# A change to a kernel

A Trainium2 kernel in raw Bass. Each change is traced through the code before it is run; then its result is given, and at the end why.

## The inputs

From the reference program:

~~~python
kernel_name = 'mk_cond_resid_d4_seqx_r8_717b29'
~~~

The reference program's inputs, by name, type and shape:

~~~text
x: float32 [32, 32, 512]
itok_B_0_15: int32 [32]
itok_B_0_2: int32 [32]
itok_B_3_7: int32 [32]
itok_Bx16_0_63: int32 [32, 16]
itok_B_207_1644: int32 [32]
L0_cond_weights: float32 [16, 32, 32]
L1_cond_W: float32 [512, 512]
L1_cond_lora_A: float32 [5, 512, 32]
L1_cond_lora_B_w: float32 [512, 32]
L2_cond_weight: float32 [8, 512, 512]
L3_cond_Wq: float32 [4096, 512]
L3_cond_Wk: float32 [1024, 512]
L3_cond_Wv: float32 [1024, 512]
L3_cond_Wo: float32 [512, 4096]
L3_cond_q_norm_w: float32 [128]
L3_cond_k_norm_w: float32 [128]
L3_cond_k_cache: float32 [64, 32, 8, 128]
L3_cond_v_cache: float32 [64, 32, 8, 128]
~~~

## The kernel

This version passes the check below. Parts that the changes do not touch are left out, as marked.

~~~python
from contextlib import ExitStack
import concourse.bass as bass
import numpy as np
from concourse import mybir
F32 = mybir.dt.float32
F32R = mybir.dt.float32r
I32 = mybir.dt.int32
ALU = mybir.AluOpType
ACT = mybir.ActivationFunctionType
AX_X = mybir.AxisListType.X
P = 128
BANK = 512
B, S, H = 32, 32, 512
TOK = B * S
TT = TOK // P
BT = P // S
KC = H // P
NS0 = 16
NL, R = 5, 32
LR = NL * R
NE = 8
D, HQ, HK = 128, 32, 8
REP = HQ // HK
QW = REP * D
WE = QW + 2 * D
QK = QW + D
PAGES, PS, NPP = 64, 32, 16
L = NPP * PS
KEYS = L + S
NCH = L // P
PPT = P // PS
QS = REP * S
ST = QS + S
THETA, EPS = 10000.0, 1e-6
SCALE = float(1.0 / np.sqrt(D))
HALF = D // 2
MASKED = 1e30
# ... lines 38 to 43 stand in the diff
class Bench:
    def __init__(self, nc, ctx, prefix):
        self.nc, self.ctx, self.prefix = nc, ctx, prefix
    def sb(self, name, shape, dt=F32):
        return self.ctx.enter_context(self.nc.sbuf_tensor(f"{self.prefix}_{name}", shape, dt))
    def psum(self, name, shape):
        return self.ctx.enter_context(self.nc.psum_tensor(f"{self.prefix}_{name}", shape, F32))
    def sem(self, name):
        return self.ctx.enter_context(self.nc.semaphore(f"{self.prefix}_{name}"))
def three_pass(pe, out, w_hi, w_lo, x_hi, x_lo, first, last):
    pe.matmul(out, w_lo, x_hi, start=first, stop=False)
    pe.matmul(out, w_hi, x_lo, start=False, stop=False)
    return pe.matmul(out, w_hi, x_hi, start=False, stop=last)
def stage_rope(nc, inp, tabs):
    with ExitStack() as ctx:
# ... lines 59 to 63 left out
        len_i = m.sb("len_i", [P, B], I32)
# ... lines 65 to 78 left out
        with nc.Block() as block:
            @block.sync
# ... lines 81 to 85 left out
            @block.gpsimd
            def _(pool):
                nc.gpsimd.iota(pos_i[:], pattern=[[0, 1]], base=0, channel_multiplier=1).then_inc(iota_done, 1)
            @block.vector
            def _(dve):
# ... lines 91 to 97 left out
                link(v.tensor_scalar(row_i[:], pos_i[:], S - 1, None, ALU.bitwise_and))
                link(v.tensor_copy(base[:], row_i[:]))
                dve.wait_ge(landed, 16 * 4)
                for b in range(BT):
                    r = slice(b * S, (b + 1) * S)
# ... lines 103 to 109 left out
                for k, (quarter, phase) in enumerate(((0.0, 0.0), (0.25, 0.5 * np.pi))):
# ... lines 111 to 114 left out
                    link(v.tensor_scalar(turns[:], turns[:], MAGIC, None, ALU.subtract))
# ... lines 116 to 120 left out
                for c, s, i in ((cq, sq, 0), (ck, sk, 1)):
                    for t in range(TT):
                        lo, hi = slice(0, HALF), slice(HALF, D)
# ... lines 124 to 127 left out
            @block.scalar
# ... lines 129 to 133 left out
def stage_layers(nc, inp, ident, xT_hi, xT_lo, x3_d):
    with ExitStack() as ctx:
# ... lines 136 to 138 left out
        idx = m.sb("idx", [1, 2, B], I32)
# ... lines 140 to 148 left out
        lab_i = m.sb("lab_i", [P, B], I32)
# ... lines 150 to 155 left out
        XM = BT * (P + S)
        x2m = m.sb("x2m", [P, 2, KC, XM])
        ps = [m.psum(f"ps{i}", [P, BANK]) for i in range(8)]
# ... lines 159 to 191 left out
        pos_of = {u: i for i, u in enumerate(uses)}
        splits = [u for u in uses if u[0] in ("W1T", "x1T", "x3T")]
        split_no = {u: i + 1 for i, u in enumerate(splits)}
# ... lines 195 to 203 left out
        with nc.Block() as block:
            @block.sync
# ... lines 206 to 224 left out
            def _(pool):
                nc.gpsimd.memset(w0[:], 0.0).then_inc(w0_zero, 1)
                nc.gpsimd.memset(ident[:], 0.0).then_inc(ident_made, 1)
# ... lines 228 to 234 left out
            def _(pe):
# ... lines 236 to 238 left out
                for n, u in enumerate(uses):
# ... lines 240 to 243 left out
                    if kind == "L0":
                        if i == 0:
                            pe.wait_ge(x_in, 16)
                            pe.wait_ge(w0_in, 16 * B)
# ... lines 248 to 253 left out
                    elif kind == "BwT":
                        pe.wait_ge(bw_rep, 1)
                        for o in range(KC):
                            src = bw_r[:, o, 0:P] if i == 0 else bw_r[:, o, P:LR]
# ... lines 258 to 307 left out
            def _(act):
                act.wait_ge(idx_in, 32)
                act.wait_ge(w0_zero, 1)
                for b in range(B):
                    s = act.value_load(idx[0:1, 0, b:b + 1], min_val=0, max_val=NS0 - 1)
                    t, r = b // BT, slice((b % BT) * S, (b % BT + 1) * S)
                    act.dma_start(w0[r, t, r], inp["L0_cond_weights"][bass.ds(s, 1)].rearrange("a c d -> (a c) d")).then_inc(w0_in, 16)
                for i, u in enumerate(uses):
                    bank, kind, j = ps[i % 8], *u
                    if u in split_no:
                        act.wait_ge(written, i + 1)
                        if kind == "W1T":
                            dst = w1_hi[:, j, :]
                            src = bank[:]
                        else:
# ... lines 323 to 325 left out
                            src = bank[:].rearrange("p (k t) -> p k t", k=KC)
                        act.activation(dst, src, ACT.Copy).then_inc(split_hi, 1)
                    elif kind == "BwT":
                        act.wait_ge(written, i + 1)
                        rows = P if j == 0 else R
                        act.activation(bw_t[0:rows, j, :], bank[0:rows, :], ACT.Copy).then_inc(bw_ready, 1)
                    elif kind == "W2T" and j % 2 == 0:
                        act.wait_ge(written, i + 1)
                        act.activation(w2t[:, j // KC, j % KC, :], bank[:], ACT.Copy).then_inc(w2_act, 1)
            @block.vector
            def _(dve):
# ... lines 337 to 347 left out
                v.tensor_tensor(a_lo[:], a_n[:], f32(a_hi[:]), ALU.subtract).then_inc(a_split, 1)
                dve.wait_ge(x_in, 16)
                for i, u in enumerate(uses):
# ... lines 351 to 356 left out
                    elif u in split_no:
                        dve.wait_ge(split_hi, split_no[u])
                        if kind == "W1T":
                            lo, hi, src = w1_lo[:, j, :], w1_hi[:, j, :], bank[:]
                        else:
                            t = slice(j * P, (j + 1) * P)
                            lo, hi, src = xT_lo[:, :, t], xT_hi[:, :, t], bank[:].rearrange("p (k t) -> p k t", k=KC)
                        v.tensor_tensor(lo, src, f32(hi), ALU.subtract).then_inc(split_lo, 1)
# ... lines 365 to 386 left out
def stage_project(nc, inp, ident, xT_hi, xT_lo, tabs, q_d, k_d, v_d, kt_d):
    N = HK * TT
    with ExitStack() as ctx:
# ... lines 390 to 406 left out
        ps = [m.psum(f"ps{i}", [P, 2 * BANK]) for i in range(2)]
# ... lines 408 to 423 left out
        turned = m.sem("turned")
# ... lines 425 to 433 left out
        UNROLL = 2 * TT
# ... lines 435 to 443 left out
        with nc.Block() as block:
            @block.sync
            def _(sp):
                def load_w(c, slot):
                    for w, rows, o in zip(w_dram, (QW, D, D), (0, REP, REP + 1)):
                        src = w.rearrange("(c o p) i -> c p o i", p=P, o=rows // P)[bass.ds(c, 1)]
                        sp.dma_start(wn[slot][:, o:o + rows // P, :],
                                     src.rearrange("a p o i -> (a p) o i")).then_inc(w_in[slot], 16)
                def load_k(t, slot):
                    src = k_rows.rearrange("(t p) c -> t p c", p=P)[bass.ds(t, 1)]
                    sp.dma_start(kn[slot][:], src.rearrange("a p c -> (a p) c")).then_inc(kn_in[slot], 16)
                sp.sem_inc(stage_free, 2)
                sp.sem_inc(kst_free, 2)
# ... lines 457 to 460 left out
                def body(it, j, tail):
                    n, c, t, slot = it * UNROLL + j, it * 2 + j // TT, j % TT, j // TT
                    if t == 0 and not tail:
                        sp.wait_ge(job_t, job_of(c, 0, False))
                        load_w(c + 2, slot)
                    sp.wait_ge(q_staged, n + 3)
                    tile = slice(t * BT, (t + 1) * BT)
                    sp.dma_start(q_d[tile, bass.ds(c, 1)].rearrange("b a d x -> d (b a) x"),
                                 qst[j % 2][:, :, 0:QS]).then_inc(stored, 16)
                    sp.dma_start(k_d[tile, :, bass.ds(c * S, S)].rearrange("b d x -> d b x"),
                                 qst[j % 2][:, :, QS:ST]).then_inc(stored, 16)
                    sp.wait_ge(v_staged, n + 1)
                    sp.dma_start(v_d[t, :, bass.ds(c * D, D)], vst[j % 4][:]).then_inc(stored, 16)
                    sp.wait_ge(stored, (n + 1) * 48)
                    sp.sem_inc(stage_free, 1)
                    if t >= TT - 2:
                        u = t % 2
                        k = c * 2 + u
                        last_head = tail and slot == 1
                        sp.wait_ge(job_act, job_of(c, WJ + u, last_head) + 1)
                        sp.wait_ge(job_dve, job_of(c, WJ + u, last_head) + 1)
                        dst = kt_d[bass.ds(k * PPT, PPT)].rearrange("g d x -> d g x")
                        sp.dma_start(dst, kst[u][:].rearrange("p g h t -> p g (h t)")).then_inc(k_stored, 16)
                        if not last_head:
                            load_k(k + 2, u)
                        sp.wait_ge(k_stored, (k + 1) * 16)
                        sp.sem_inc(kst_free, 1)
                loop(sp, body)
            @block.tensor
            def _(pe):
                def weight_job(g, slot):
                    for i in range(4):
                        k, o = (g, i) if g < KC else ((g - KC) * 2 + i // 2, REP + i % 2)
                        t = pe.transpose(pw[:, g % 2, i * P:(i + 1) * P], wn[slot][:, o, k * P:(k + 1) * P], ident[:])
                    t.then_inc(job_t, 1)
                def cache_job(slot):
                    for h in range(HK):
                        o = pw[:, h // 4, (h % 4) * P:(h % 4 + 1) * P]
                        t = pe.transpose(o, kn[slot][:, h * D:(h + 1) * D], ident[:])
                    t.then_inc(job_t, 1)
                def multiply(j):
                    t, slot = j % TT, j // TT % 2
                    tok = slice(t * P, (t + 1) * P)
                    for out, cols in ((ps[j % 2][:, 0:QW], slice(0, QW)), (ps[j % 2][:, QW:WE], slice(QW, WE))):
                        for k in range(KC):
                            last = three_pass(pe, out, xT_hi[:, k, tok], xT_lo[:, k, tok], wt_hi[slot][:, k, cols],
                                              wt_lo[slot][:, k, cols], k == 0, k == KC - 1)
# ... lines 508 to 516 left out
                def body(it, j, tail):
                    n, c, t, slot = it * UNROLL + j, it * 2 + j // TT, j % TT, j // TT
                    last_head = tail and slot == 1
                    if t >= WJ or not last_head:
                        pe.wait_ge(job_dve, job_of(c, t, last_head))
                        pe.wait_ge(job_act, job_of(c, t, last_head))
                        if t == 0:
                            pe.wait_ge(w_in[1 - slot], (it + 1 + slot) * 48)
                        if t < WJ:
                            weight_job(t, 1 - slot)
                        else:
                            pe.wait_ge(kn_in[t % 2], (c + 1) * 16)
                            cache_job(t % 2)
                    if not (tail and j >= UNROLL - 2):
                        pe.wait_ge(roped, n + 1)
                        pe.wait_ge(v_staged, n + 1)
                        multiply(j + 2)
                    pe.wait_ge(normed, n + 1)
                    pe.wait_ge(q_staged, n + 2)
                    for h in range(REP + 1):
                        o = pt[:, h * P:(h + 1) * P]
                        last = pe.transpose(o, qn[j % 2][:, h * P:(h + 1) * P], ident[:])
                    last.then_inc(turned, 1)
                loop(pe, body)
            def split_of(g, slot):
                if g < KC:
                    return wt_hi[slot][:, g, 0:QW], wt_lo[slot][:, g, 0:QW], pw[:, g, :] if g < 2 else pw[:, g % 2, :]
                k = slice((g - KC) * 2, (g - KC) * 2 + 2)
                return (wt_hi[slot][:, k, QW:WE], wt_lo[slot][:, k, QW:WE],
                        pw[:, g % 2, :].rearrange("p (k c) -> p k c", k=2))
            def keys_of(half, slot):
                return (kst[slot][:, :, half * 4:half * 4 + 4, :].rearrange("p g h t -> p h g t"),
                        pw[:, half, :].rearrange("p (h g t) -> p h g t", h=4, g=PPT))
            @block.scalar
            def _(act):
                act.sem_inc(q_staged, 2)
                for g in range(WJ):
                    hi, _, bank = split_of(g, 0)
                    act.wait_ge(job_t, g + 1)
                    act.activation(hi, bank, ACT.Copy).then_inc(job_act, 1)
                def squares(j, n):
                    act.wait_ge(mm_done, n + 1)
                    if not isinstance(n, int) or n >= 2:
                        act.wait_ge(reduced, n - 1)
                    act.activation(sq[j % 2][:, 0:QW], ps[j % 2][:, 0:QW], ACT.Square).then_inc(q_squared, 1)
                    act.wait_ge(k_roped, n + 1)
                    act.activation(sq[j % 2][:, QW:QK], ps[j % 2][:, QW:QK], ACT.Square).then_inc(squared, 1)
                    if not isinstance(n, int) or n >= 4:
                        act.wait_ge(stage_free, n - 1)
                    act.activation(vst[j % 4][:], ps[j % 2][:, QK:WE], ACT.Copy).then_inc(v_staged, 1)
                squares(0, 0)
                squares(1, 1)
                def body(it, j, tail):
                    n, c, t, slot = it * UNROLL + j, it * 2 + j // TT, j % TT, j // TT
                    last_head = tail and slot == 1
                    if t >= WJ or not last_head:
                        act.wait_ge(job_t, job_of(c, t, last_head) + 1)
                        if t < WJ:
                            hi, _, bank = split_of(t, 1 - slot)
                            act.activation(hi, bank, ACT.Copy).then_inc(job_act, 1)
                        else:
                            act.wait_ge(kst_free, c * 2 + t % 2 + 1)
                            dst, bank = keys_of(0, t % 2)
                            act.activation(dst, bank, ACT.Copy).then_inc(job_act, 1)
                    if not (tail and j >= UNROLL - 2):
                        squares(j + 2, n + 2)
                    act.wait_ge(turned, n + 1)
                    act.wait_ge(stage_free, n + 1)
                    q_src = pt[:, 0:QW].rearrange("p (h b t) -> p b h t", h=REP, b=BT)
                    k_src = pt[:, QW:QK].rearrange("p (b t) -> p b t", b=BT)
                    act.activation(qst[j % 2][:, :, 0:QS].rearrange("p b (h t) -> p b h t", h=REP), q_src, ACT.Copy)
                    act.activation(qst[j % 2][:, :, QS:ST], k_src, ACT.Copy).then_inc(q_staged, 1)
                loop(act, body)
            @block.vector
            def _(dve):
                v = nc.vector
                for g in range(WJ):
                    hi, lo, bank = split_of(g, 0)
                    dve.wait_ge(job_act, g + 1)
                    v.tensor_tensor(lo, bank, f32(hi), ALU.subtract).then_inc(job_dve, 1)
                def rope(j, n):
                    t, s = j % TT, j % 2
                    dve.wait_ge(mm_done, n + 1)
                    if not isinstance(n, int) or n >= 2:
                        dve.wait_ge(normed, n - 1)
                    q = ps[s][:, 0:QW].rearrange("p (h d) -> p h d", h=REP)
                    a = ta[s][:, 0:QW].rearrange("p (h d) -> p h d", h=REP)
                    b = tb[s][:, 0:QW].rearrange("p (h d) -> p h d", h=REP)
                    lo, hi = slice(0, HALF), slice(HALF, D)
                    k = ps[s][:, QW:QK]
# ... lines 607 to 617 left out
                def body(it, j, tail):
                    n, c, t, slot = it * UNROLL + j, it * 2 + j // TT, j % TT, j // TT
                    last_head = tail and slot == 1
                    if t >= WJ or not last_head:
                        if t < WJ:
                            hi, lo, bank = split_of(t, 1 - slot)
                            dve.wait_ge(job_act, job_of(c, t, last_head) + 1)
                            v.tensor_tensor(lo, bank, f32(hi), ALU.subtract).then_inc(job_dve, 1)
                        else:
                            dve.wait_ge(job_t, job_of(c, t, last_head) + 1)
                            dve.wait_ge(kst_free, c * 2 + t % 2 + 1)
                            dst, bank = keys_of(1, t % 2)
                            v.tensor_copy(dst, bank).then_inc(job_dve, 1)
                    if not (tail and j >= UNROLL - 2):
                        rope(j + 2, n + 2)
                loop(dve, body)
            @block.gpsimd
            def _(pool):
# ... lines 636 to 639 left out
                def body(it, j, tail):
                    n, s = it * UNROLL + j, j % 2
                    pool.wait_ge(roped, n + 1)
                    g.tensor_tensor(ta[s][:], ta[s][:], tb[s][:], ALU.add).then_inc(pool_step, 1)
                    pool.wait_ge(reduced, n + 1)
                    pool.wait_ge(q_staged, n + 1)
                    g.tensor_tensor(rs[s][:], ss[s][:], floor[:], ALU.add).then_inc(pool_step, 1)
                    pool.wait_ge(pool_step, n * 3 + 3)
                    g.tensor_tensor(rstd[s][:], rs[s][:], power[:], ALU.pow).then_inc(pool_step, 1)
                    pool.wait_ge(pool_step, n * 3 + 4)
                    r = rstd[s][:].rearrange("p (h a) -> p h a", a=1).broadcast_to([P, REP + 1, D])
                    rows = lambda x: x[s][:].rearrange("p (h d) -> p h d", h=REP + 1)
                    g.tensor_tensor(rows(qn), rows(ta), r, ALU.mult).then_inc(normed, 1)
                loop(pool, body)
def stage_attend(nc, inp, ident, q_d, k_d, v_d, kt_d, o_d):
    GROUP = 4
# ... lines 656 to 661 stand in the diff
        PA = (PG + 1) // 2
# ... lines 663 to 668 stand in the diff
        table = m.sb("table", [1, B * NPP], I32)
        len_i = m.sb("len_i", [P, B], I32)
        lens = m.sb("lens", [P, B])
        key_no = m.sb("key_no", [P, PAD])
        mask = [m.sb(f"mask{i}", [P, PAD]) for i in range(2)]
        neg = [m.sb(f"neg{i}", [P, PAD]) for i in range(2)]
        nmax = [m.sb(f"nmax{i}", [P, 1]) for i in range(2)]
        prob = [m.sb(f"prob{i}", [P, KEYS]) for i in range(2)]
        total = [m.sb(f"total{i}", [P, 1]) for i in range(2)]
        inv = [m.sb(f"inv{i}", [P, 1]) for i in range(2)]
        pT = m.sb("pT", [P, NCH + 1, P])
        ost = [m.sb(f"ost{i}", [P, HK, P]) for i in range(2)]
        ps = [m.psum(f"ps{i}", [P, 2, BANK]) for i in range(2)]
        pa = m.psum("pa", [P, BANK])
        pb = m.psum("pb", [P, BANK])
        po = [m.psum(f"po{i}", [P, BANK]) for i in range(2)]
        NA = 2
        table_in = m.sem("table_in")
        lens_in = m.sem("lens_in")
# ... lines 688 to 693 stand in the diff
        may_reduce = m.sem("may_reduce")
        scored = m.sem("scored")
        maxed = m.sem("maxed")
# ... lines 697 to 808 stand in the diff
                for j in range(UNROLL):
                    body(B // 2 - 1, j, True)
            @block.vector
            def _(dve):
                v = nc.vector
                for i in range(2):
                    v.memset(ps[i][:, 1, KB:KA], 0.0).then_inc(padded, 1)
                dve.wait_ge(lens_in, 16)
                v.tensor_copy(lens[:], len_i[:]).then_inc(lens_ready, 1)
                def smallest(j):
                    halves = [a.rearrange("p (a k) -> p a k", a=2) for a in (neg[j % 2][:], mask[j // HK % 2][:])]
                    v.tensor_tensor_reduce(halves[0], halves[1], ps[j % 2][:, :, 0:KA], 1.0, 3.0e38,
# ... lines 821 to 826 stand in the diff
                        dve.wait_ge(masked, b + 1)
                    dve.sem_inc(may_reduce, 1)
                    smallest(j)
                def normalize(j, n):
                    dve.wait_ge(exped, n + 1)
                    v.reciprocal(inv[j % 2][:], total[j % 2][:]).then_inc(inverted, 1)
                    dve.wait_ge(inverted, n + 1)
                    v.tensor_scalar(prob[j % 2][:], prob[j % 2][:], inv[j % 2][:, 0:1], None, ALU.mult).then_inc(normed, 1)
                dve.wait_ge(padded, 2)
                dve.wait_ge(numbered, 3)
# ... lines 837 to 853 stand in the diff
                with dve.Fori(0, B // 2 - 1) as it:
                    for j in range(UNROLL):
                        body(it, j, False)
                for j in range(UNROLL):
                    body(B // 2 - 1, j, True)
# ... lines 859 to 886 stand in the diff
                    for j in range(UNROLL):
                        body(it, j, False)
                for j in range(UNROLL):
                    body(B // 2 - 1, j, True)
def stage_output(nc, inp, ident, o_d, x3_d, out_d):
    CH = HQ * D // P
    Q = 4
    CQ = CH // Q
    UNROLL = 2 * Q
    SL = 8
    CS = CH // SL
    with ExitStack() as ctx:
# ... lines 899 to 902 left out
        o_n = [m.sb(f"o_n{i}", [P, BT, CQ * S]) for i in range(2)]
# ... lines 904 to 908 left out
        py = [m.psum(f"py{i}", [P, BANK]) for i in range(2)]
# ... lines 910 to 920 left out
        with nc.Block() as block:
            @block.sync
            def _(sp):
                def load_w(s):
                    src = inp["L3_cond_Wo"][:, s * CS * P:(s + 1) * CS * P].rearrange("(o p) e -> p o e", p=P)
                    sp.dma_start(wn[s % 2][:], src).then_inc(w_in[s % 2], 16)
                def load_o(it, i):
                    t, q, s = it * 2 + i // Q, i % Q, i % 2
                    src = o_d[bass.ds(t * BT, BT), :, q * CQ * S:(q + 1) * CQ * S].rearrange("b d x -> d b x")
                    sp.dma_start(o_n[s][:], src).then_inc(o_in[s], 16)
                    if q == 0:
                        x = x3_d[bass.ds(t, 1)].rearrange("a p h -> (a p) h")
# ... lines 933 to 939 left out
                def store(t, s):
                    sp.wait_ge(summed, t + 1)
                    sp.dma_start(out_d[bass.ds(t, 1)].rearrange("a p h -> (a p) h"), y[s][:]).then_inc(stored[s], 16)
                def body(it, i, first, tail):
                    u = it * UNROLL + i
                    if not (tail and i + 2 >= UNROLL):
                        sp.wait_ge(o_lo_done, u + 1)
                        if (i + 2) % Q == 0 and not (first and i + 2 == Q):
                            sp.wait_ge(summed, it * 2 + (i + 2) // Q - 1)
                        load_o(it, i + 2)
                    if i % Q == 1 and not (first and i == 1):
                        store(it * 2 + i // Q - 1, (i // Q + 1) % 2)
                for i in range(UNROLL):
                    body(0, i, True, False)
                with sp.Fori(1, TT // 2 - 1) as it:
                    for i in range(UNROLL):
                        body(it, i, False, False)
                for i in range(UNROLL):
                    body(TT // 2 - 1, i, False, True)
# ... lines 959 to 961 left out
            @block.tensor
            def _(pe):
                for c in range(CH):
# ... lines 965 to 969 left out
                    for o in range(KC):
                        t = pe.transpose(pw[c % 4][:, o * P:(o + 1) * P], wn[s % 2][:, o, c % CS * P:(c % CS + 1) * P], ident[:])
                    t.then_inc(w_turned, 1)
                pe.wait_ge(w_lo, CH)
                def body(it, i, tail):
                    u, q = it * UNROLL + i, i % Q
                    pe.wait_ge(o_lo_done, u + 1)
                    if q == 0 and not (isinstance(it, int) and it == 0):
                        pe.wait_ge(summed, it * 2 + i // Q - 1)
                    for c in range(CQ):
                        w = q * CQ + c
                        last = three_pass(pe, py[i // Q][:], o_hi[i % 2][:, c, :], o_lo[i % 2][:, c, :], wt_hi[:, w, :],
                                          wt_lo[:, w, :], w == 0, w == CH - 1)
                    last.then_inc(unit_done, 1)
                for i in range(UNROLL):
                    body(0, i, False)
                with pe.Fori(1, TT // 2) as it:
                    for i in range(UNROLL):
                        body(it, i, False)
            @block.scalar
            def _(act):
                for c in range(CH):
                    act.wait_ge(w_turned, c + 1)
                    act.activation(wt_hi[:, c, :], pw[c % 4][:], ACT.Copy).then_inc(w_hi, 1)
                def body(it, i):
                    u = it * UNROLL + i
                    act.wait_ge(o_in[i % 2], (it * (UNROLL // 2) + i // 2 + 1) * 16)
                    if not isinstance(u, int) or u >= 2:
                        act.wait_ge(unit_done, u - 1)
                    src = o_n[i % 2][:].rearrange("p b (c t) -> p c b t", c=CQ)
                    dst = o_hi[i % 2][:].rearrange("p c (b t) -> p c b t", b=BT)
                    act.activation(dst, src, ACT.Copy).then_inc(o_hi_done, 1)
                for i in range(UNROLL):
                    body(0, i)
                with act.Fori(1, TT // 2) as it:
                    for i in range(UNROLL):
                        body(it, i)
            @block.vector
            def _(dve):
                v = nc.vector
                for c in range(CH):
                    dve.wait_ge(w_hi, c + 1)
                    v.tensor_tensor(wt_lo[:, c, :], pw[c % 4][:], f32(wt_hi[:, c, :]), ALU.subtract).then_inc(w_lo, 1)
                def add(t, s, round_of, first):
                    dve.wait_ge(unit_done, t * Q + Q)
                    dve.wait_ge(x3_in[s], (round_of + 1) * 16)
                    if not first:
                        dve.wait_ge(stored[s], round_of * 16)
                    v.tensor_tensor(y[s][:], x3[s][:], py[s][:], ALU.add).then_inc(summed, 1)
                def body(it, i, peeled):
                    u = it * UNROLL + i
                    dve.wait_ge(o_hi_done, u + 1)
                    src = o_n[i % 2][:].rearrange("p b (c t) -> p c b t", c=CQ)
                    dst = o_lo[i % 2][:].rearrange("p c (b t) -> p c b t", b=BT)
                    hi = f32(o_hi[i % 2][:]).rearrange("p c (b t) -> p c b t", b=BT)
                    v.tensor_tensor(dst, src, hi, ALU.subtract).then_inc(o_lo_done, 1)
                    if i == 1 and not peeled:
                        add(it * 2 - 1, 1, it - 1, isinstance(it, int))
                    if i == Q + 1:
                        add(it * 2, 0, it, peeled)
                for i in range(UNROLL):
                    body(0, i, True)
                for i in range(UNROLL):
                    body(1, i, False)
                with dve.Fori(2, TT // 2) as it:
                    for i in range(UNROLL):
                        body(it, i, False)
                add(TT - 1, 1, TT // 2 - 1, False)
def program(nc, inp, out):
    x3_d = nc.dram_tensor("x3_scratch", [TT, P, H], F32).ap()
    q_d = nc.dram_tensor("q_scratch", [B, HK, D, QS], F32).ap()
    k_d = nc.dram_tensor("k_scratch", [B, D, HK * S], F32).ap()
    v_d = nc.dram_tensor("v_scratch", [TT, P, HK * D], F32).ap()
    kt_d = nc.dram_tensor("kt_scratch", [PAGES, D, HK * PS], F32).ap()
    o_d = nc.dram_tensor("o_scratch", [B, D, HK * P], F32).ap()
    with ExitStack() as ctx:
        ident = ctx.enter_context(nc.sbuf_tensor("ident", [P, P], F32))
        with ExitStack() as early:
            xT_hi = early.enter_context(nc.sbuf_tensor("xT_hi", [P, KC, TOK], F32R))
            xT_lo = early.enter_context(nc.sbuf_tensor("xT_lo", [P, KC, TOK], F32R))
            stage_layers(nc, inp, ident, xT_hi, xT_lo, x3_d)
            tabs = [early.enter_context(nc.sbuf_tensor(f"tab{i}", [P, TT, D], F32)) for i in range(4)]
            stage_rope(nc, inp, tabs)
            stage_project(nc, inp, ident, xT_hi, xT_lo, tabs, q_d, k_d, v_d, kt_d)
        v_rows = v_d.rearrange("t (b s) c -> (t b) s c", s=S)
        stage_attend(nc, inp, ident, q_d, k_d, v_rows, kt_d, o_d)
        stage_output(nc, inp, ident, o_d, x3_d, out.rearrange("(t b) s h -> t (b s) h", b=BT))
# ... lines 1057 to 1073 left out
~~~

## The check

Each version is built for the chip and then run in the instruction-level simulator with its race detector on. The run must end, and the outputs must be finite and agree with the reference within bounds. A version can fail by a data race, a semaphore race, a deadlock, NaN or inf, wrong values, a read of memory that it has not written, or a refusal by the build. The simulator fills memory that was never written with NaN and refuses most reads of bytes that still belong to an earlier tile.

## Change 1, to the kernel above

~~~diff
--- before.py
+++ after.py
@@ -38,6 +38,7 @@
 MAGIC = 1.5 * 2.0**23
 TWO_PI_HI = 6.28125
 TWO_PI_LO = float(2.0 * np.pi - TWO_PI_HI)
+IN_RANGE = "the block table holds numbers of pages"
 PI_IN = float(np.nextafter(np.float32(np.pi), np.float32(0.0)))
 def f32(ap):
     return ap.bitcast(F32)
@@ -656,6 +657,9 @@
     UNROLL = 2 * HK
     N = B * HK
     AHEAD = 3
+    SPLITS = 4
+    POOL_PAGES = 6
+    EARLY = 6
     with ExitStack() as ctx:
         m = Bench(nc, ctx, "att")
         PG = NPP + 1
@@ -663,6 +667,10 @@
         KA, KB = PA * PS, (PG - PA) * PS
         PAD = 2 * KA
         kT = [m.sb(f"kT{i}", [P, PG, HK, PS]) for i in range(2)]
+        k_hi = [m.sb(f"k_hi{i}", [P, PG, PS], F32R) for i in range(SPLITS)]
+        k_lo = [m.sb(f"k_lo{i}", [P, PG, PS], F32R) for i in range(SPLITS)]
+        q_hi = [m.sb(f"q_hi{i}", [P, QS], F32R) for i in range(SPLITS)]
+        q_lo = [m.sb(f"q_lo{i}", [P, QS], F32R) for i in range(SPLITS)]
         vc = [m.sb(f"vc{i}", [P, NCH, HK * D]) for i in range(2)]
         q = [m.sb(f"q{i}", [P, HK, QS]) for i in range(2)]
         vn = [m.sb(f"vn{i}", [S, HK * D]) for i in range(2)]
@@ -688,6 +696,11 @@
         lens_ready = m.sem("lens_ready")
         kq_in = [m.sem(f"kq_in{i}") for i in range(2)]
         v_in = [m.sem(f"v_in{i}") for i in range(2)]
+        k_hi_done = m.sem("k_hi_done")
+        q_hi_done = m.sem("q_hi_done")
+        k_split = m.sem("k_split")
+        q_split = m.sem("q_split")
+        v_pool_in = [m.sem(f"v_pool_in{i}") for i in range(2)]
         numbered = m.sem("numbered")
         padded = m.sem("padded")
         masked = m.sem("masked")
@@ -697,112 +710,144 @@
         exped = m.sem("exped")
         inverted = m.sem("inverted")
         normed = m.sem("normed")
-        turned = m.sem("turned")
+        turned_a = m.sem("turned_a")
+        turned_b = m.sem("turned_b")
         out_a = m.sem("out_a")
         out_b = m.sem("out_b")
         valued = m.sem("valued")
         o_staged = m.sem("o_staged")
-        o_stored = m.sem("o_stored")
-        ost_free = m.sem("ost_free")
-        def pages_of(b, engine):
-            return nc.values_load_multi_w_load_instructions(table[0:1, bass.ds(b * NPP, NPP)], engines=[engine],
-                                                            min_val=0, max_val=PAGES - 1)[1]
+        o_stored = [m.sem(f"o_stored{i}") for i in range(2)]
+        def pages_of(b, first, count, engine):
+            return nc.values_load_multi_w_load_instructions(table[0:1, bass.ds(b * NPP + first, count)], engines=[engine],
+                                                            min_val=0, max_val=PAGES - 1,
+                                                            skip_runtime_bounds_check_because=IN_RANGE)[1]
         v_pages = inp["L3_cond_v_cache"].rearrange("g s h d -> g s (h d)")
+        def load_keys(eng, b, slot, pages):
+            eng.dma_start(q[slot][:], q_d[bass.ds(b, 1)].rearrange("a h d x -> d (a h) x")).then_inc(kq_in[slot], 16)
+            eng.dma_start(kT[slot][:, NPP].rearrange("p h t -> p (h t)"),
+                          k_d[bass.ds(b, 1)].rearrange("a d x -> (a d) x")).then_inc(kq_in[slot], 16)
+            for j, page in enumerate(pages):
+                eng.dma_start(kT[slot][:, j].rearrange("p h t -> p (h t)"),
+                              kt_d[bass.ds(page, 1)].rearrange("a d x -> (a d) x")).then_inc(kq_in[slot], 16)
+        def load_page(eng, slot, j, page, sem):
+            r = slice(j % PPT * PS, (j % PPT + 1) * PS)
+            eng.dma_start(vc[slot][r, j // PPT, :], v_pages[bass.ds(page, 1)].rearrange("a s c -> (a s) c")).then_inc(sem, 16)
+        def load_values(eng, b, slot, pages):
+            eng.dma_start(vn[slot][:], v_d[bass.ds(b, 1)].rearrange("a s c -> (a s) c")).then_inc(v_in[slot], 16)
+            for j in range(NPP - POOL_PAGES):
+                load_page(eng, slot, j, pages[j], v_in[slot])
         with nc.Block() as block:
             @block.sync
             def _(sp):
                 sp.dma_start(table[:], inp["itok_Bx16_0_63"].rearrange("(a b) j -> a (b j)", a=1)).then_inc(table_in, 16)
                 sp.dma_start(len_i[:], inp["itok_B_207_1644"].partition_broadcast(P)).then_inc(lens_in, 16)
+                for slot in range(2):
+                    sp.sem_inc(o_stored[slot], 16)
                 sp.wait_ge(table_in, 16)
-                sp.sem_inc(ost_free, 2)
-                def load(b, slot):
-                    sp.dma_start(q[slot][:], q_d[bass.ds(b, 1)].rearrange("a h d x -> d (a h) x")).then_inc(kq_in[slot], 16)
-                    sp.dma_start(kT[slot][:, NPP].rearrange("p h t -> p (h t)"),
-                                 k_d[bass.ds(b, 1)].rearrange("a d x -> (a d) x")).then_inc(kq_in[slot], 16)
-                    for j, g in enumerate(pages_of(b, mybir.EngineType.SP)):
-                        sp.dma_start(kT[slot][:, j].rearrange("p h t -> p (h t)"),
-                                     kt_d[bass.ds(g, 1)].rearrange("a d x -> (a d) x")).then_inc(kq_in[slot], 16)
-                load(0, 0)
-                load(1, 1)
+                for slot in range(2):
+                    pages = pages_of(slot, 0, NPP, mybir.EngineType.SP)
+                    load_keys(sp, slot, slot, pages)
+                load_values(sp, 1, 1, pages)
                 def body(it, tail):
                     for slot in range(2):
                         b = it * 2 + slot
                         if not tail:
-                            sp.wait_ge(scored, b * HK + HK)
-                            load(b + 2, slot)
+                            pages = pages_of(b + 2, 0, NPP, mybir.EngineType.SP)
+                            sp.wait_ge(q_split, (b + 1) * HK)
+                            sp.wait_ge(k_split, (b + 1) * HK)
+                            load_keys(sp, b + 2, slot, pages)
+                            sp.wait_ge(valued, (b + 1) * HK)
+                            load_values(sp, b + 2, slot, pages)
                         sp.wait_ge(o_staged, (b + 1) * (HK // GROUP) + 2)
                         sp.dma_start(o_d[bass.ds(b, 1)].rearrange("a d x -> (a d) x"),
-                                     ost[slot][:].rearrange("p h x -> p (h x)")).then_inc(o_stored, 16)
-                        sp.wait_ge(o_stored, (b + 1) * 16)
-                        sp.sem_inc(ost_free, 1)
+                                     ost[slot][:].rearrange("p h x -> p (h x)")).then_inc(o_stored[slot], 16)
                 with sp.Fori(0, B // 2 - 1) as it:
                     body(it, False)
                 body(B // 2 - 1, True)
+                for slot in range(2):
+                    sp.wait_ge(o_stored[slot], (B // 2 + 1) * 16)
             @block.gpsimd
             def _(pool):
                 g = nc.gpsimd
+                pool.wait_ge(table_in, 16)
+                for slot in range(2):
+                    pages = pages_of(slot, NPP - POOL_PAGES, POOL_PAGES, mybir.EngineType.Pool)
+                    for i, page in enumerate(pages):
+                        load_page(pool, slot, NPP - POOL_PAGES + i, page, v_pool_in[slot])
                 g.iota(key_no[:, 0:L], pattern=[[1, L]], base=0, channel_multiplier=0,
                        allow_small_or_imprecise_dtypes=True).then_inc(numbered, 1)
                 g.memset(key_no[:, L:KEYS], -1.0).then_inc(numbered, 1)
                 g.memset(key_no[:, KEYS:PAD], MASKED).then_inc(numbered, 1)
-                pool.wait_ge(table_in, 16)
-                def load(b, slot):
-                    pool.dma_start(vn[slot][:], v_d[bass.ds(b, 1)].rearrange("a s c -> (a s) c")).then_inc(v_in[slot], 16)
-                    for j, page in enumerate(pages_of(b, mybir.EngineType.Pool)):
-                        r = slice(j % PPT * PS, (j % PPT + 1) * PS)
-                        pool.dma_start(vc[slot][r, j // PPT, :], v_pages[bass.ds(page, 1)].rearrange("a s c -> (a s) c")).then_inc(v_in[slot], 16)
-                load(0, 0)
-                load(1, 1)
-                with pool.Fori(0, B // 2 - 1) as it:
-                    for slot in range(2):
-                        b = it * 2 + slot
-                        pool.wait_ge(valued, b * HK + HK)
-                        load(b + 2, slot)
+                def split(j, n):
+                    pool.wait_ge(k_hi_done, n + 1)
+                    g.tensor_tensor(k_lo[j % SPLITS][:], kT[j // HK % 2][:, :, j % HK, :], f32(k_hi[j % SPLITS][:]),
+                                    ALU.subtract).then_inc(k_split, 1)
+                def body(it, j, first, tail):
+                    split(j, it * UNROLL + j)
+                    i = (j % HK + 2) % HK
+                    b = j // HK + (i < 2)
+                    if i < POOL_PAGES and not (first and b < 2) and not (tail and b >= 2):
+                        page, = pages_of(it * 2 + b, NPP - POOL_PAGES + i, 1, mybir.EngineType.Pool)
+                        pool.wait_ge(valued, (it * 2 + b - 1) * HK)
+                        load_page(pool, b % 2, NPP - POOL_PAGES + i, page, v_pool_in[b % 2])
+                for j in range(UNROLL):
+                    body(0, j, True, False)
+                with pool.Fori(1, B // 2 - 1) as it:
+                    for j in range(UNROLL):
+                        body(it, j, False, False)
+                for j in range(UNROLL):
+                    body(B // 2 - 1, j, False, True)
             @block.tensor
             def _(pe):
-                def scores(j, it=None):
-                    s, h = j // HK % 2, j % HK
-                    pe.matmul(ps[j % 2][:, 0, 0:KA], q[s][:, h, :], kT[s][:, 0:PA, h, :], start=True, stop=True)
-                    pe.matmul(ps[j % 2][:, 1, 0:KB], q[s][:, h, :], kT[s][:, PA:PG, h, :], start=True, stop=True).then_inc(scored, 1)
+                def scores(j, n):
+                    i, x = j % 2, j % SPLITS
+                    pe.wait_ge(q_split, n + 1)
+                    pe.wait_ge(k_split, n + 1)
+                    three_pass(pe, ps[i][:, 0, 0:KA], q_hi[x][:], q_lo[x][:], k_hi[x][:, 0:PA, :], k_lo[x][:, 0:PA, :], True, True)
+                    three_pass(pe, ps[i][:, 1, 0:KB], q_hi[x][:], q_lo[x][:], k_hi[x][:, PA:PG, :], k_lo[x][:, PA:PG, :],
+                               True, True).then_inc(scored, 1)
                 def turn(j):
                     p = prob[j % 2]
-                    for c in range(NCH):
-                        o = pa[:, c * P:(c + 1) * P] if c < NA else pb[:, (c - NA) * P:(c - NA + 1) * P]
-                        pe.transpose(o, p[:, c * P:(c + 1) * P], ident[:])
-                    pe.transpose(pb[0:S, (NCH - NA) * P:(NCH - NA + 1) * P], p[:, L:KEYS], ident[:]).then_inc(turned, 1)
-                def values(j):
+                    for c in range(NA, NCH):
+                        pe.transpose(pb[:, (c - NA) * P:(c - NA + 1) * P], p[:, c * P:(c + 1) * P], ident[:])
+                    pe.transpose(pb[0:S, (NCH - NA) * P:(NCH - NA + 1) * P], p[:, L:KEYS], ident[:]).then_inc(turned_b, 1)
+                    for c in range(NA):
+                        t = pe.transpose(pa[:, c * P:(c + 1) * P], p[:, c * P:(c + 1) * P], ident[:])
+                    t.then_inc(turned_a, 1)
+                def values(j, n):
                     s, h = j // HK % 2, j % HK
                     cols = slice(h * D, (h + 1) * D)
                     o = po[j // GROUP % 2][:, j % GROUP * P:(j % GROUP + 1) * P]
-                    for c in range(NCH):
-                        pe.matmul(o, vc[s][:, c, cols], pT[:, c, :], start=(c == 0), stop=False)
-                    pe.matmul(o, vn[s][:, cols], pT[0:S, NCH, :], start=False, stop=True).then_inc(valued, 1)
+                    pe.wait_ge(out_b, n + 1)
+                    for c in range(NA, NCH):
+                        pe.matmul(o, vc[s][:, c, cols], pT[:, c, :], start=(c == NA), stop=False)
+                    pe.matmul(o, vn[s][:, cols], pT[0:S, NCH, :], start=False, stop=False)
+                    pe.wait_ge(out_a, n + 1)
+                    for c in range(NA):
+                        t = pe.matmul(o, vc[s][:, c, cols], pT[:, c, :], start=False, stop=(c == NA - 1))
+                    t.then_inc(valued, 1)
                 pe.wait_ge(padded, 2)
-                pe.wait_ge(kq_in[0], 16 * (PG + 1))
-                scores(0)
-                scores(1)
+                scores(0, 0)
+                scores(1, 1)
                 pe.wait_ge(normed, 1)
                 turn(0)
                 pe.wait_ge(maxed, 1)
-                scores(2)
+                scores(2, 2)
                 def body(it, j, tail):
                     n = it * UNROLL + j
                     b = it * 2 + j // HK
-                    pe.wait_ge(out_a, n + 1)
-                    pe.wait_ge(out_b, n + 1)
                     if j % GROUP == 0:
                         pe.wait_ge(o_staged, it * (UNROLL // GROUP) + j // GROUP + 1)
                     if j % HK == 0:
-                        pe.wait_ge(v_in[j // HK], (it + 1) * 16 * PG)
-                    values(j)
+                        pe.wait_ge(v_in[j // HK], (it + 1) * (PG - POOL_PAGES) * 16)
+                        pe.wait_ge(v_pool_in[j // HK], (it + 1) * POOL_PAGES * 16)
+                    values(j, n)
                     if not (tail and j + 1 >= UNROLL):
                         pe.wait_ge(normed, n + 2)
                         turn(j + 1)
                     if not (tail and j + AHEAD >= UNROLL):
                         pe.wait_ge(maxed, n + 2)
-                        if (j + AHEAD) % HK == 0:
-                            pe.wait_ge(kq_in[(j + AHEAD) // HK % 2], (it + (j + AHEAD) // UNROLL + 1) * 16 * (PG + 1))
-                        scores(j + AHEAD)
+                        scores(j + AHEAD, n + AHEAD)
                 with pe.Fori(0, B // 2 - 1) as it:
                     for j in range(UNROLL):
                         body(it, j, False)
@@ -821,6 +866,15 @@
                                            ALU.add, ALU.min, nmax[j % 2][:]).then_inc(maxed, 1)
                 def make_mask(b, slot):
                     v.tensor_scalar(mask[slot][:], key_no[:], lens[:, bass.ds(b, 1)], MASKED, ALU.is_ge, ALU.mult).then_inc(masked, 1)
+                def split_q(j, n, it):
+                    if not isinstance(n, int) or n >= SPLITS:
+                        dve.wait_ge(scored, n - SPLITS + 1)
+                    if j % HK == 0:
+                        dve.wait_ge(kq_in[j // HK % 2], (it + j // UNROLL + 1) * 16 * (PG + 1))
+                    src = q[j // HK % 2][:, j % HK, :]
+                    v.tensor_copy(q_hi[j % SPLITS][:], src).then_inc(q_hi_done, 1)
+                    dve.wait_ge(q_hi_done, n + 1)
+                    v.tensor_tensor(q_lo[j % SPLITS][:], src, f32(q_hi[j % SPLITS][:]), ALU.subtract).then_inc(q_split, 1)
                 def minimum(j, n, b):
                     dve.wait_ge(scored, n + 1)
                     if j % HK == 0:
@@ -837,17 +891,25 @@
                 dve.wait_ge(lens_ready, 1)
                 make_mask(0, 0)
                 make_mask(1, 1)
+                split_q(0, 0, 0)
+                split_q(1, 1, 0)
                 minimum(0, 0, 0)
+                split_q(2, 2, 0)
+                split_q(3, 3, 0)
                 minimum(1, 1, 0)
                 normalize(0, 0)
+                for i in range(SPLITS, EARLY):
+                    split_q(i, i, 0)
                 def body(it, j, tail):
                     n = it * UNROLL + j
-                    dve.wait_ge(turned, n + 1)
+                    dve.wait_ge(turned_a, n + 1)
                     v.tensor_copy(pT[:, 0:NA, :], pa[:, 0:NA * P].rearrange("p (c q) -> p c q", c=NA)).then_inc(out_a, 1)
                     if not (tail and j + 1 >= UNROLL):
                         normalize(j + 1, n + 1)
                     if not (tail and j + 2 >= UNROLL):
                         minimum(j + 2, n + 2, it * 2 + (j + 2) // HK)
+                    if not (tail and j + EARLY >= UNROLL):
+                        split_q(j + EARLY, n + EARLY, it)
                     if not tail and j % HK == HK - 2:
                         dve.wait_ge(maxed, n + 2)
                         make_mask(it * 2 + 2 + j // HK, j // HK)
@@ -859,28 +921,44 @@
             @block.scalar
             def _(act):
                 act.sem_inc(o_staged, 2)
+                act.wait_ge(table_in, 16)
+                load_values(act, 0, 0, pages_of(0, 0, NPP, mybir.EngineType.Activation))
                 def exps(j, n):
                     act.wait_ge(maxed, n + 1)
                     act.activation(prob[j % 2][:], neg[j % 2][:, 0:KEYS], ACT.Exp, bias=nmax[j % 2][:, 0:1], scale=-1.0,
                                    accum_out=total[j % 2][:]).then_inc(exped, 1)
                 def keep(n):
-                    act.wait_ge(turned, n + 1)
+                    act.wait_ge(turned_b, n + 1)
                     act.activation(pT[:, NA:NCH, :], pb[:, 0:(NCH - NA) * P].rearrange("p (c q) -> p c q", q=P), ACT.Copy)
                     act.activation(pT[0:S, NCH, :], pb[0:S, (NCH - NA) * P:(NCH - NA + 1) * P], ACT.Copy).then_inc(out_b, 1)
+                def split_k(j, n, it):
+                    if not isinstance(n, int) or n >= SPLITS:
+                        act.wait_ge(scored, n - SPLITS + 1)
+                    if j % HK == 0:
+                        act.wait_ge(kq_in[j // HK % 2], (it + j // UNROLL + 1) * 16 * (PG + 1))
+                    act.activation(k_hi[j % SPLITS][:], kT[j // HK % 2][:, :, j % HK, :], ACT.Copy).then_inc(k_hi_done, 1)
+                split_k(0, 0, 0)
+                split_k(1, 1, 0)
                 exps(0, 0)
+                split_k(2, 2, 0)
+                split_k(3, 3, 0)
                 exps(1, 1)
                 keep(0)
+                for i in range(SPLITS, EARLY):
+                    split_k(i, i, 0)
                 def body(it, j, tail):
                     n = it * UNROLL + j
                     if not (tail and j + 2 >= UNROLL):
                         exps(j + 2, n + 2)
                     if not (tail and j + 1 >= UNROLL):
                         keep(n + 1)
+                    if not (tail and j + EARLY >= UNROLL):
+                        split_k(j + EARLY, n + EARLY, it)
                     if j % GROUP == GROUP - 1:
                         g = j // GROUP
                         act.wait_ge(valued, n + 1)
                         if g % 2 == 0:
-                            act.wait_ge(ost_free, it * 2 + j // HK + 1)
+                            act.wait_ge(o_stored[j // HK], (it + 1) * 16)
                         act.activation(ost[j // HK][:, g % 2 * GROUP:(g % 2 + 1) * GROUP, :],
                                        po[g % 2][:].rearrange("p (h q) -> p h q", h=GROUP), ACT.Copy).then_inc(o_staged, 1)
                 with act.Fori(0, B // 2 - 1) as it:
~~~

### Trace

1. Hunks in order.
 - `IN_RANGE` string; `SPLITS = 4`, `POOL_PAGES = 6`, `EARLY = 6`.
 - Four buffers each of `k_hi`, `k_lo`, `q_hi`, `q_lo`, in F32R.
 - New semaphores `k_hi_done`, `q_hi_done`, `k_split`, `q_split`, `v_pool_in[2]`; `turned` becomes `turned_a`/`turned_b`; `o_stored` becomes two; `ost_free` goes.
 - SP loads keys and ten value pages, and stores `ost`. Pool loads six value pages and makes `k_lo`. PE runs `three_pass` scores and reorders `turn`/`values`. DVE makes the q splits. ACT makes `k_hi`, loads values of batch 0, and waits on `o_stored`.

2. Space and shapes. The new SBUF is 8 x 17 x 32 x 4 = 17408 B plus 8 x 128 x 4 = 4096 B. The large printed tensors are kT 34816, vc 32768, q 8192, vn 8192, ost 8192. With the smaller ones the stage is near 134 KB per partition, well below about 208 KiB. PSUM is unchanged: ps 4 banks, pa, pb, po 2. Score widths are KA = 288 and KB = 256, each in one bank. `k_hi[x][:, 0:PA, :]` gives 9 x 32 = 288, the rest 8 x 32 = 256. Shapes agree.

3. Operands. Pool's `k_lo` subtract reads only kT and k_hi, both SBUF, so the Trainium skill's bar on PSUM for that engine is not touched. q_hi and q_lo come from DVE, k_hi from ACT, k_lo from Pool, each written through its F32R handle. All four names have a writer before `scores`, which waits `q_split` and `k_split` at n + 1.

4. Can a split buffer be overwritten early? `split_k(n)` waits `scored >= n - 3`, so scores(n-4), the last reader, is finished. Pool's earlier read of k_hi preceded `k_split`, which that score awaited. Pool writes k_lo only after `k_hi_done >= n + 1`, so it inherits the order. q_hi waits `scored` likewise; q_lo follows behind `q_hi_done`, a single-engine count. For n < 4 the buffers are fresh; n = 4 needs scored 1, n = 5 needs scored 2.

5. Have kT and q landed? Each batch brings 2 + 16 = 18 DMAs = PG + 1. In the loop, index j + 6 runs to 21: 8 to 15 wait (it+1)*288 on slot 1, 16 to 21 wait (it+2)*288 on slot 0. ACT and DVE each wait for themselves. Pool follows through `k_hi_done`. SP reloads after `q_split` and `k_split` reach (b+1)*8, when all three readers are done and both kq_in waits have passed. No two batches share one wait.

6. Values by SP and ACT: 1 + 10 = 11 = PG - POOL_PAGES DMAs per batch; PE waits (it+1)*176. Batch 0 comes from ACT, 1 from SP, later ones after `valued >= (b+1)*8`, behind PE's earlier wait. ACT waits `table_in` before reading the table.

7. Pool pages. `i = (j % HK + 2) % HK`: j = 6, 7 give i = 0, 1 of b = 1; j = 8..11 give i = 2..5 of b = 1; j = 14, 15 give i = 0, 1 of b = 2; j = 0..3 finish b = 0. At it = 0 only j = 14, 15 load (batch 2, valued >= 8). At it = 1, j = 0..3 finish batch 2, and batch 3 waits valued >= 16. At it = 15 the b = 2 loads are skipped. Every batch gets exactly six, on rows 10 + i, and slot batch - 2 is finished. PE's (it+1)*96 matches.

8. Could Pool block PE? At n = 16it + 6 Pool waits for values(16it - 1), which needs scores through 16it + 1; k_split already reached 16it + 7. Conversely, values(16it) needs page 5, issued after split(16it + 3). ACT issues that split in body 16it - 3, waiting for scores(16it - 1), which PE issues in body 16it - 4. Both directions have slack.

9. Start-up order. DVE: q splits 0, 1, minimum 0, splits 2, 3, minimum 1, normalize 0, splits 4, 5. ACT: k splits 0, 1, exp 0, splits 2, 3, exp 1, keep 0, splits 4, 5. PE: scores 0, 1, turn 0, scores 2, values 0. Minimum 1 needs scored 2, which needs only splits 0 and 1. Then normed 1 releases turn 0, and out_a/out_b release values 0. DVE split n+6 needs scores(n+2), issued in PE body n-1. At n = 3 ACT has issued split 9 (scored 6, PE body 2) and keep 4 before waiting valued 4. `keep(4)` needs turn 4, which PE issues after values(3), itself fed by keep 3. No cycle.

10. Split turn. pb transposes finish with `turned_b`, then pa with `turned_a`. Does anything reuse prob after only pb? `exps(n+2)` waits `maxed n+3`, and that minimum sits behind DVE's `turned_a n+1`, the last transpose. Closed. ACT reading pb beside PE writing pa uses different banks. turn(n+1) follows values(n), which waited both `out_b` and `out_a`, so pa, pb and pT are free; the TensorE page states matmuls complete in program order.

11. Accumulation in po: start at c = 2, then 3, vn, 0, 1 with stop. One start per group, and earlier groups in the bank are already complete, so clearing bits harms none. Scores likewise start once per bank, and the padded columns 256:288 of bank 1 keep their zero data.

12. Stores. SP adds 16 to each `o_stored`. ACT at it = 0 waits 16; at it = 1 it waits 32, the first store. The next store of a slot follows ACT's staging, hence that wait. The end value is 17 x 16, equal to `(B // 2 + 1) * 16`. The Trainium skill's DMA page says a DMA semaphore must be 0 at first DMA use; this one holds 16. Counts stay sound and no increment meets the wrong wait, but a strict builder or simulator could object. The printed lines do not show such a check.

13. SP order at b: keys after the splits of b, values after valued, then the store after o_staged (b+1)*2+2. Keys of b+2 need only splits through 8b+7 and the store of b-1, and are first wanted in body 8b+10. No block.

14. Weighing: counts, slots and reuse all close. The riskiest new access is Pool's k_lo write with its kT read, closed by `pool.wait_ge(k_hi_done, n + 1)` behind ACT's `scored` and `kq_in` waits. The residual doubts are the preloaded `o_stored` and builder acceptance of the new load argument. The forecast is a pass.

Verdict before the run: it passes the check (chance of passing: 82 in 100).

### Result

The version passed the check.

## Why change 1 passed

A near version deadlocked:

~~~text
DeadlockException: Deadlock detected!
simulate(): machine quiescent with 39 timeline(s) still parked — deadlock:
  core 0 I-10784: parked on SemWait { wait: SyncWait { sync_type: semaphore, id: 161, ant_name: Some("att_kq_split"), wait_mode: sem_ge_reg, wait_value: None, wait_reg: Some("SP_tmp_6781") }, receive_overhead_ns: 0 }
  core 0 I-7157: parked on SemWait { wait: SyncWait { sync_type: semaphore, id: 158, ant_name: Some("att_k_hi_done"), wait_mode: sem_ge_imm, wait_value: Some(3), wait_reg: None }, receive_overhead_ns: 35 }
[cut]
~~~

From that version to this one:

~~~diff
--- before.py
+++ after.py
@@ -700,5 +700,5 @@
         q_hi_done = m.sem("q_hi_done")
         k_split = m.sem("k_split")
-        kq_split = m.sem("kq_split")
+        q_split = m.sem("q_split")
         v_pool_in = [m.sem(f"v_pool_in{i}") for i in range(2)]
         numbered = m.sem("numbered")
@@ -754,5 +754,6 @@
                         if not tail:
                             pages = pages_of(b + 2, 0, NPP, mybir.EngineType.SP)
-                            sp.wait_ge(kq_split, (b + 1) * HK)
+                            sp.wait_ge(q_split, (b + 1) * HK)
+                            sp.wait_ge(k_split, (b + 1) * HK)
                             load_keys(sp, b + 2, slot, pages)
                             sp.wait_ge(valued, (b + 1) * HK)
@@ -801,5 +802,6 @@
                 def scores(j, n):
                     i, x = j % 2, j % SPLITS
-                    pe.wait_ge(kq_split, n + 1)
+                    pe.wait_ge(q_split, n + 1)
+                    pe.wait_ge(k_split, n + 1)
                     three_pass(pe, ps[i][:, 0, 0:KA], q_hi[x][:], q_lo[x][:], k_hi[x][:, 0:PA, :], k_lo[x][:, 0:PA, :], True, True)
                     three_pass(pe, ps[i][:, 1, 0:KB], q_hi[x][:], q_lo[x][:], k_hi[x][:, PA:PG, :], k_lo[x][:, PA:PG, :],
@@ -873,6 +875,5 @@
                     v.tensor_copy(q_hi[j % SPLITS][:], src).then_inc(q_hi_done, 1)
                     dve.wait_ge(q_hi_done, n + 1)
-                    dve.wait_ge(k_split, n + 1)
-                    v.tensor_tensor(q_lo[j % SPLITS][:], src, f32(q_hi[j % SPLITS][:]), ALU.subtract).then_inc(kq_split, 1)
+                    v.tensor_tensor(q_lo[j % SPLITS][:], src, f32(q_hi[j % SPLITS][:]), ALU.subtract).then_inc(q_split, 1)
                 def minimum(j, n, b):
                     dve.wait_ge(scored, n + 1)
@@ -891,7 +892,9 @@
                 make_mask(0, 0)
                 make_mask(1, 1)
-                for i in range(SPLITS):
-                    split_q(i, i, 0)
+                split_q(0, 0, 0)
+                split_q(1, 1, 0)
                 minimum(0, 0, 0)
+                split_q(2, 2, 0)
+                split_q(3, 3, 0)
                 minimum(1, 1, 0)
                 normalize(0, 0)
~~~

The place easiest to break is the start-up order of DVE, ACT and Pool. ACT issues `split_k(0, 0, 0)` and `split_k(1, 1, 0)`, then `exps(0, 0)`, which waits for `maxed` 1. The third `k_hi_done` comes only after that.

In the near version DVE ran four `split_q` calls before `minimum(0, 0, 0)`, each with `dve.wait_ge(k_split, n + 1)`. `split_q(2)` waited for `k_split` 3, so for Pool. Pool waited for ACT's third `k_hi_done`, ACT for `maxed` 1, and DVE's `minimum(0, 0, 0)` stood behind `split_q(2)`. I-7157, parked on `att_k_hi_done` with value 3, fits Pool's wait in `split(2, 2)`. I-10784 is SP's wait on `att_kq_split`, a consequence. DVE's and ACT's waits are not in the printed part of the message, so those links come from the code.

This version drops the `k_split` wait from `split_q` and places splits 2 and 3 after `minimum(0, 0, 0)`. PE joins the halves itself with `pe.wait_ge(q_split, n + 1)` and `pe.wait_ge(k_split, n + 1)`, and SP waits for both before it reloads. Scores 0 need only split 0, and `minimum(0, 0, 0)` no longer stands behind a wait for `k_split` 3, so `maxed` 1 arrives. By the code either alteration alone would break this start-up cycle; not run. The rule is that each engine takes its own waits in order.

The trace in hindsight. The forecast was right. Step 9 decided it: it listed the start-up order on DVE, ACT and PE and found that "Minimum 1 needs scored 2, which needs only splits 0 and 1". Step 4 supplied the `scored` distances and step 8 the Pool page waits; their counts hold on recounting.

Step 5 is false in "8 to 15 wait (it+1)*288 on slot 1, 16 to 21 wait (it+2)*288 on slot 0". The test `j % HK == 0` makes only indices 8 and 16 wait; the others follow in order on the same engine, so the conclusion stands.

The result settles step 12's and step 14's doubts about the preloaded `o_stored` and the new load argument for the build and the simulator only. Neither was run on a chip.

To carry over. When work is split over several engines with a prologue, follow each engine's waits in issue order. Check that no engine waits for a later item of another before it issues the step that the other needs first.
